# A change to a kernel

A Trainium2 kernel in raw Bass. Each change is traced through the code before it is run; then its result is given, and at the end why.

## The inputs

From the reference program:

~~~python
kernel_name = 'mk_seq_preln_d1_jaxref_r8_34f60e'
_drawn_inputs = setup_inputs
def setup_inputs(seed: int=0):
    np.random.seed(seed)
    _w = jnp.asarray
    def _L0_attn_setup():
        import jax, jax.numpy as jnp
        import numpy as np
        EPS = 1e-05
        NUM_HEADS = 16
        FEATURE_DIM = 16
        CHUNK = 64
        def _phi(x):
            f = x.shape[-1]
            return (x[..., :, None] * x[..., None, :]).reshape(*x.shape[:-1], f * f)
        key = jax.random.key(seed)
        ks = jax.random.split(key, 5)
        b, l, d = (4, 256, 128)
        h, f = (NUM_HEADS, FEATURE_DIM)
        hd = d // h
        scale = 0.02
        return {'hidden_states': jax.random.normal(ks[0], (b, l, d), jnp.float32), 'Wq': jax.random.normal(ks[1], (d, h * f), jnp.float32) * scale, 'Wk': jax.random.normal(ks[2], (d, h * f), jnp.float32) * scale, 'Wv': jax.random.normal(ks[3], (d, h * hd), jnp.float32) * scale, 'Wo': jax.random.normal(ks[4], (h * hd, d), jnp.float32) * scale}
    _L0_attn_in = _L0_attn_setup()
    def _L0_ffn_setup():
        import jax, jax.numpy as jnp
        import numpy as np
        B, S, D, E, K = (4, 256, 128, 8, 2)
        H = 4 * D
        key = jax.random.key(seed)
        ks = jax.random.split(key, 4)
        sc = lambda n: 1.0 / np.sqrt(n)
        return {'x': jax.random.normal(ks[0], (B, S, D), jnp.float32), 'gate_w': jax.random.normal(ks[1], (D, E), jnp.float32) * sc(D), 'gate_b': jnp.zeros((E,), jnp.float32), 'w1': jax.random.normal(ks[2], (E, D, H), jnp.float32) * sc(D), 'b1': jnp.zeros((E, H), jnp.float32), 'w2': jax.random.normal(ks[3], (E, H, D), jnp.float32) * sc(H), 'b2': jnp.zeros((E, D), jnp.float32)}
    _L0_ffn_in = _L0_ffn_setup()
    _d = {'L0_attn_hidden_states': _L0_attn_in['hidden_states'], 'L0_attn_Wq': _L0_attn_in['Wq'], 'L0_attn_Wk': _L0_attn_in['Wk'], 'L0_attn_Wv': _L0_attn_in['Wv'], 'L0_attn_Wo': _L0_attn_in['Wo'], 'L0_ffn_gate_w': _L0_ffn_in['gate_w'], 'L0_ffn_gate_b': _L0_ffn_in['gate_b'], 'L0_ffn_w1': _L0_ffn_in['w1'], 'L0_ffn_b1': _L0_ffn_in['b1'], 'L0_ffn_w2': _L0_ffn_in['w2'], 'L0_ffn_b2': _L0_ffn_in['b2']}
    _x0 = _d['L0_attn_hidden_states']
    _d['L0_attn_hidden_states'] = jax.random.normal(jax.random.fold_in(jax.random.key(seed), 1), (16, 256, 128), dtype=_x0.dtype)
    del _x0
    return _d
def setup_inputs(seed=0):
    import zlib
    import numpy as np
    out = dict(_drawn_inputs(seed))
    spreads = {'L0_ffn_gate_b': (0.0, 0.1), 'L0_ffn_b1': (0.0, 0.1), 'L0_ffn_b2': (0.0, 0.1)}
    factors = {}
    for name, (base, spread) in spreads.items():
        noise = np.random.default_rng([zlib.crc32(name.encode()), seed]).standard_normal(out[name].shape)
        drawn = base * np.exp(spread * noise) if base else spread * noise
        out[name] = jnp.asarray(drawn.astype(out[name].dtype))
    for name, factor in factors.items():
        out[name] = (out[name] * factor).astype(out[name].dtype)
    return out
~~~

## The kernel

This version passes the check below. Parts that the changes do not touch are left out, as marked.

~~~python
import numpy as np
import concourse.bass as bass
from concourse import mybir
from contextlib import ExitStack
def after(engine, semaphore, count):
    if not (isinstance(count, int) and count <= 0):
        engine.wait_ge(semaphore, count)
def attention_moe_kernel(nc, x, Wq, Wk, Wv, Wo, gate_w, gate_b, w1, b1, w2, b2, out):
    fp32 = mybir.dt.float32
    bf16 = mybir.dt.bfloat16
    i32 = mybir.dt.int32
    ALU = mybir.AluOpType
    ACT = mybir.ActivationFunctionType
    AX = mybir.AxisListType
    NB, L, D = x.shape
    P = 128
    NTK = L // P
    H, F, HD = 16, 16, 8
    E, _, FF = w1.shape
    FC = FF // P
    TOK = NB * L
    LN_EPS = 1e-5
    ATT_EPS = 1e-5
    TINY = 1e-30
    Q_SCALE = float(F) ** -0.5
    HG = P // F
    NG = H // HG
    GROUPS = 4
    GH = H // GROUPS
    STRIP = 32
    SUB = 16
    SW = L + P
    PAIR = 2
    NP = NB // PAIR
    PT = PAIR * NTK
    DE = D + E
    ROWW = D + 3
    MEAN, FACTOR, IDCOL = D, D + 1, D + 2
    REGION = TOK + P
    PADDED = REGION // P // 2 + 1
    NOWHERE = TOK
    TILES = TOK // P + E - 1
    XR, W1, Y, XWT = 12, 6, 4, 4
    PARTS = (0, TILES // 3, 2 * TILES // 3, TILES)
    SP_PARTS = (0, 3) + PARTS[1:]
    region = nc.dram_tensor("expert_rows", (E * REGION + P, ROWW), fp32, kind="Internal").ap()
    ctx = ExitStack()
    with ctx:
        def sb(name, shape, dt=fp32):
            return ctx.enter_context(nc.sbuf_tensor(name, shape, dt))
        def sem(name):
            return ctx.enter_context(nc.semaphore(name))
        wq_sb = sb("wq_sb", [P, H * F])
        wk_sb = sb("wk_sb", [P, H * F])
        wv_sb = sb("wv_sb", [P, DE])
        wo_sb = sb("wo_sb", [P, DE])
        woT = sb("woT", [P, D])
# ... lines 58 to 66 left out
        before = sb("before", [P, P], bf16)
        ones = sb("ones", [P, P], bf16)
        minus_half = sb("minus_half", [P, PAIR, NTK])
        parity_i = sb("parity_i", [P, 1], i32)
        parity = sb("parity", [P, 2])
        number1_i = sb("number1_i", [P, E], i32)
        number1 = sb("number1", [P, E])
        ties = sb("ties", [P, E, E])
        base = sb("base", [P, E])
        pad_rows = sb("pad_rows", [P, PADDED, ROWW])
        tile_i = sb("tile_i", [1, TILES], i32)
        tile_no = sb("tile_no", [1, TILES])
        rows = sb("rows", [P, NB, NTK, ROWW])
        stats1 = sb("stats1", [P, NB, NTK, 6])
        mv1 = sb("mv1", [P, NB, NTK, 2])
        ve1 = sb("ve1", [P, NB, NTK])
        rstd1 = sb("rstd1", [P, NB, NTK])
        std1 = sb("std1", [P, NB, NTK])
        xn = [sb(f"xn{i}", [P, NTK, D]) for i in range(2)]
        xnT = [sb(f"xnT{i}", [P, L]) for i in range(2)]
        q_sb = [sb(f"q_sb{i}", [P, NG * L]) for i in range(2)]
        k_sb = [[sb(f"k_sb{i}{r}", [P, NG * L]) for r in range(2)] for i in range(2)]
        v_ext = [sb(f"v_ext{i}", [P, NTK, 2, H // 2, STRIP]) for i in range(2)]
        scores = [sb(f"scores{g}", [P, GH, 3, P]) for g in range(GROUPS)]
        u_sb = sb("u_sb", [P, NG * L])
        den = sb("den", [P, NG * NTK, HG])
        rden = sb("rden", [P, NG * NTK, HG])
        o_sb = sb("o_sb", [P, NTK, NG, HG * HD])
        oT = sb("oT", [P, L])
        stats2 = sb("stats2", [P, NB, NTK, 6])
        ve2 = sb("ve2", [P, NB, NTK])
        rstd2 = sb("rstd2", [P, NB, NTK])
        raw_x = sb("raw_x", [P, NB, NTK, E])
# ... lines 100 to 134 left out
        xwT = [sb(f"xwT{i}", [P, P]) for i in range(XWT)]
        hT = [sb(f"hT{i}", [P, FF]) for i in range(2)]
        y_sb = [sb(f"y_sb{i}", [P, D]) for i in range(Y)]
        sc = ctx.enter_context(nc.psum_tensor("sc", [P, GH, 512], fp32))
        av, p5, p6, p7 = [ctx.enter_context(nc.psum_tensor(n, [P, 512], fp32)) for n in ("av", "p5", "p6", "p7")]
        projected = p7[:, 0:NTK * DE].rearrange("p (j d) -> p j d", j=NTK)
        counted = p7[:, NTK * DE:NTK * DE + (PT + 1) * E]
        up_bank = [[sc[:, 0, :], sc[:, 1, :]], [sc[:, 2, :], sc[:, 3, :]]]
        xw_bank = av[:, :]
        down_bank = [p5[:, :], p6[:, :]]
        attn_w = sem("attn_w")
        gate_in = sem("gate_in")
        bias_in = sem("bias_in")
# ... lines 148 to 150 left out
        pool_step = sem("pool_step")
        dve_const = sem("dve_const")
        gate_step = sem("gate_step")
        gate_made = sem("gate_made")
        x_in = [sem(f"x_in{b}") for b in range(NB)]
# ... lines 156 to 167 left out
        v_ready = sem("v_ready")
        scored = sem("scored")
        squared = sem("squared")
        masked = sem("masked")
# ... lines 172 to 204 left out
        b1_done = sem("b1_done")
        b1_ready = sem("b1_ready")
        down_done = sem("down_done")
        y_begun = sem("y_begun")
        y_ready = sem("y_ready")
        y_out = [sem(f"y_out{i}") for i in range(Y)]
        ATTN_WEIGHTS = 4 * 16
        MOE_WEIGHTS = 3 * 16
        PADS = 3 * 16
        CORE, LATE, TAIL, LOGITS, CHOICE, SEND = 1, 2, 3, 4, 5, 6
        PERIODS = range(-1, NB + SEND)
        def of(p, lag):
            return p - lag if 0 <= p - lag < NB else None
        def pair_of(p, lag):
            return (p - lag) // PAIR if 0 <= p - lag < NB and (p - lag) % PAIR == 0 else None
        def ln1_count(b):
            return b + 1 if b < PAIR else b // PAIR + PAIR
        def of_pair(t, k):
            return t[:, PAIR * k:PAIR * k + PAIR]
        def flat(ap):
            return ap.rearrange("p b j -> p (b j)")
        def numbers(engine, table, parts, t, most):
            end = parts[parts.index(t) + 1]
            return nc.values_load_multi_w_load_instructions(
                table[0:1, t:end], engines=[engine.engine], min_val=0, max_val=most,
                skip_runtime_bounds_check_because="the table's entries are clamped to that range")[1]
        def written(engine, t):
            if t >= 0:
                engine.wait_ge(y_out[t % Y], 16 * (t // Y + 1))
        block = ctx.enter_context(nc.Block())
        @block.sync
        def _(sp):
            def load_x(b):
                sp.dma_start(rows[:, b, :, 0:D], x[b].rearrange("(j p) d -> p j d", p=P)).then_inc(x_in[b], 16)
            load_x(0)
            for dst, src in ((wq_sb, Wq), (wk_sb, Wk)):
                sp.dma_start(dst[:, :], src).then_inc(attn_w, 16)
            load_x(1)
            sp.dma_start(gw_sb[:, :], gate_w).then_inc(gate_in, 16)
            sp.dma_start(wo_sb[:, 0:D], Wo).then_inc(attn_w, 16)
            sp.dma_start(wv_sb[:, 0:D], Wv).then_inc(attn_w, 16)
            for b in range(2, 6):
                load_x(b)
            sp.dma_start(gb_sb[:, :], gate_b.partition_broadcast(P)).then_inc(bias_in, 16)
            for b in range(6, NB):
                load_x(b)
            sp.dma_start(w2_sb[:, :].rearrange("p (e c n) -> p e c n", e=E, c=FC),
                         w2.rearrange("e (c f) n -> f e c n", c=FC)).then_inc(moe_w, 16)
            sp.dma_start(b1_rows[:, :], b1.rearrange("e (c f) -> (e c) f", f=P)).then_inc(moe_w, 16)
            sp.dma_start(b2_sb[:, :], b2.rearrange("e n -> (e n)").partition_broadcast(P)).then_inc(moe_w, 16)
            sp.wait_ge(pool_const, 1)
            regions = region[0:E * REGION, :].rearrange("(e r) w -> e r w", e=E)
            half = (PADDED - 1) * P
            for lo, n in ((0, PADDED - 1), (half, PADDED)):
                pads = regions[:, lo:lo + n * P, :].rearrange("e (p k) w -> p e (k w)", p=P)
                sp.dma_start(pads, pad_rows[:, 0:n, :].rearrange("p k w -> p (k w)").unsqueeze(1)
                             .broadcast_to([P, E, n * ROWW])).then_inc(pads_in, 16)
            sp.dma_start(region[E * REGION:E * REGION + P, :], pad_rows[:, 0, :]).then_inc(pads_in, 16)
            sp.wait_ge(table_ready, 1)
            for t in range(TILES):
                if t in SP_PARTS:
                    part = t
                    at_row = numbers(sp, row_i, SP_PARTS, t, E * REGION)
                    e = numbers(sp, expert_i, SP_PARTS, t, E - 1)
                if t == 0:
                    sp.wait_ge(rows_out, 16 * NB * NTK)
                written(sp, t - XR)
                sp.dma_start(xr[t % XR][:, :], region[bass.ds(at_row[t - part], P), :]).then_inc(xr_in[t % XR], 16)
                after(sp, up_done, t - W1 + 1)
                sp.dma_start(w1_t[t % W1][:, :], w1[bass.ds(e[t - part], 1)].rearrange("e d n -> d (e n)")
                             ).then_inc(w1_in[t % W1], 16)
            for t in range(TILES - Y, TILES):
                written(sp, t)
        @block.scalar
        def _(act):
            def copy_gate():
                act.wait_ge(gate_step, 1)
                nc.scalar.copy(wv_sb[:, D:DE], av[:, 0:E]).then_inc(gate_made, 1)
                act.wait_ge(gate_step, 2)
                nc.scalar.copy(woT[:, :], p7[:, 0:D]).then_inc(gate_made, 1)
            def copy_gated_output():
                act.wait_ge(gate_step, 3)
                nc.scalar.copy(wo_sb[:, D:DE], av[:, 0:E]).then_inc(gate_made, 1)
            def square(b, g):
                act.wait_ge(scored, GROUPS * b + g + 1)
                after(act, av_done, GROUPS * (b - 1) + g + 1)
                nc.scalar.activation(scores[g][:, :, :, :].rearrange("p c a t -> p c (a t)"), sc[:, :, 0:SW],
                                     ACT.Square, scale=Q_SCALE).then_inc(squared, 1)
            def exponent(k):
                act.wait_ge(shifted_ready, k + 1)
                after(act, onehot_ready, k)
                nc.scalar.activation(expo[:, :, :], shifted[:, :, :], ACT.Exp).then_inc(expo_ready, 1)
            def copy_xnT(b):
                act.wait_ge(tn_done, b + 1)
                after(act, v_done, b - 1)
                nc.scalar.copy(xnT[b % 2][:, :], p6[:, 0:L]).then_inc(xnT_ready, 1)
            def copy_q(b):
                act.wait_ge(q_done, b + 1)
                after(act, scored, GROUPS * (b - 1))
                nc.scalar.copy(q_sb[b % 2][:, :], p6[:, :]).then_inc(q_ready, 1)
            def copy_u(b):
                act.wait_ge(av_done, GROUPS * (b + 1))
                after(act, tu_done, b)
                nc.scalar.copy(u_sb[:, :], av[:, :]).then_inc(u_ready, 1)
            def copy_oT(b):
                act.wait_ge(to_done, b + 1)
                after(act, wo_done, b)
                nc.scalar.copy(oT[:, :], p7[:, 0:L]).then_inc(oT_ready, 1)
            copy_gate()
            copy_gated_output()
# ... lines 315 to 334 left out
            def copy_xwT(t):
                act.wait_ge(xwt_done, t + 1)
                after(act, up_done, t - XWT + 1)
                nc.scalar.copy(xwT[t % XWT][:, :], xw_bank[:, 0:P]).then_inc(xwT_ready, 1)
            def relu_low(t, e):
                act.wait_ge(up_done, t + 1)
                after(act, down_done, t - 1)
                for c in range(FC // 2):
                    ins = nc.scalar.activation(hT[t % 2][:, c * P:(c + 1) * P], up_bank[t % 2][0][:, c * P:(c + 1) * P],
                                               ACT.Relu, bias=b1_sb[:, bass.ds(e * FC + c, 1)])
                ins.then_inc(hT_low, 1)
            act.wait_ge(b1_done, 1)
            nc.scalar.copy(b1_sb[:, :], down_bank[0][:, 0:E * FC]).then_inc(b1_ready, 1)
            act.wait_ge(table_ready, 1)
            act.wait_ge(b1_ready, 1)
# ... lines 350 to 359 left out
        def _(pool):
            nc.gpsimd.memset(ident[:, :], 0.0)
            nc.gpsimd.memset(before[:, :], 1.0)
            nc.gpsimd.memset(ones[:, :], 1.0)
            nc.gpsimd.memset(minus_half[:, :, :], -0.5)
            nc.gpsimd.memset(ties[:, :, :], -TINY)
            nc.gpsimd.memset(base[:, :], -float(REGION))
            nc.gpsimd.iota(parity_i[:, :], pattern=[[0, 1]], base=0, channel_multiplier=1).then_inc(pool_step, 1)
            pool.wait_ge(pool_step, 1)
            nc.gpsimd.affine_select(out=ident[:, :], in_=ident[:, :], compare_op=ALU.not_equal, fill=1.0,
                                    base=0, pattern=[[-1, P]], channel_multiplier=1).then_inc(pool_step, 1)
            nc.gpsimd.affine_select(out=before[:, :], in_=before[:, :], compare_op=ALU.is_gt, fill=0.0,
                                    base=0, pattern=[[1, P]], channel_multiplier=-1)
            nc.gpsimd.affine_select(out=ties[:, :, :], in_=ties[:, :, :], compare_op=ALU.is_gt, fill=TINY,
                                    base=0, pattern=[[1, E], [-1, E]], channel_multiplier=0)
            nc.gpsimd.iota(number1_i[:, :], pattern=[[1, E]], base=1, channel_multiplier=0)
            nc.gpsimd.iota(tile_i[:, :], pattern=[[1, TILES]], base=0, channel_multiplier=0).then_inc(pool_step, 1)
            pool.wait_ge(pool_step, 3)
            nc.gpsimd.tensor_copy(number1[:, :], number1_i[:, :])
            nc.gpsimd.tensor_copy(tile_no[:, :], tile_i[:, :])
            def mask(b, g):
                pool.wait_ge(squared, GROUPS * b + g + 1)
                nc.gpsimd.affine_select(out=scores[g][:, :, 0:2, :], in_=scores[g][:, :, 0:2, :],
                                        compare_op=ALU.is_ge, fill=0.0, base=0,
                                        pattern=[[0, GH], [0, 2], [1, P]], channel_multiplier=-1).then_inc(masked, 1)
            def norm1_root(n, at):
                pool.wait_ge(ln1_stats, n)
                nc.gpsimd.tensor_scalar_add(ve1[:, at, :], mv1[:, at, :, 1], LN_EPS).then_inc(ln1_var, 1)
                pool.wait_ge(ln1_var, n)
                nc.gpsimd.tensor_tensor(rstd1[:, at, :], ve1[:, at, :], minus_half[:, 0:at.stop - at.start, :],
                                        ALU.pow).then_inc(ln1_rstd, 1)
            def norm2_root(k):
                pool.wait_ge(ln2_stats, PAIR * k + PAIR)
                nc.gpsimd.tensor_scalar_add(of_pair(ve2, k), of_pair(rows, k)[:, :, :, FACTOR],
                                            LN_EPS).then_inc(ln2_var, 1)
                pool.wait_ge(ln2_var, k + 1)
                nc.gpsimd.tensor_tensor(of_pair(rstd2, k), of_pair(ve2, k), minus_half[:, :, :],
                                        ALU.pow).then_inc(ln2_rstd, 1)
            def scatter(b):
                pool.wait_ge(slots_ready, b // PAIR + 1)
                if b == 0:
                    pool.wait_ge(pads_in, PADS)
                for j in range(NTK):
                    nc.gpsimd.indirect_dma_start(
                        out=region, out_offset=bass.IndirectOffsetOnAxis(ap=slot_i[:, b, j:j + 1], axis=0),
                        in_=rows[:, b, j, :], in_offset=None).then_inc(rows_out, 16)
            for b in range(PAIR):
                norm1_root(b + 1, slice(b, b + 1))
            nc.gpsimd.memset(pad_rows[:, :, :], 0.0)
            nc.gpsimd.iota(rows[:, :, :, IDCOL].bitcast(i32), pattern=[[L, NB], [P, NTK]], base=0,
                           channel_multiplier=1).then_inc(pool_step, 1)
            pool.wait_ge(pool_step, 4)
            nc.gpsimd.memset(pad_rows[:, :, IDCOL].bitcast(i32), NOWHERE).then_inc(pool_const, 1)
            for p in PERIODS:
                core, send, roots1, logits = of(p, CORE), of(p, SEND), pair_of(p, -3), pair_of(p, LOGITS)
                if core is not None:
                    mask(core, 0)
                if roots1 is not None and roots1 > 0:
# ... lines 418 to 428 left out
            for t in range(TILES):
                pool.wait_ge(y_ready, t + 1)
                nc.gpsimd.indirect_dma_start(
                    out=out.rearrange("b l d -> (b l) d"),
                    out_offset=bass.IndirectOffsetOnAxis(ap=xr[t % XR][:, IDCOL:IDCOL + 1].bitcast(i32), axis=0),
                    in_=y_sb[t % Y][:, :], in_offset=None,
                    bounds_check=TOK - 1, oob_is_err=False).then_inc(y_out[t % Y], 16)
        @block.vector
        def _(dve):
            def norm1_stats(batches, n):
                for b in batches:
                    dve.wait_ge(x_in[b], 16)
                    for j in range(NTK):
                        ins = nc.vector.bn_stats(stats1[:, b, j, :], rows[:, b, j, 0:D])
                ins.then_inc(ln1_step, 1)
                dve.wait_ge(ln1_step, n)
                for b in batches:
                    for j in range(NTK):
                        ins = nc.vector.bn_aggr(mv1[:, b, j, :], stats1[:, b, j, :])
                ins.then_inc(ln1_stats, 1)
            def norm1_apply(b):
                dve.wait_ge(ln1_rstd, ln1_count(b))
                after(dve, tn_done, b - 1)
                for j in range(NTK):
                    ins = nc.vector.tensor_scalar(xn[b % 2][:, j, :], rows[:, b, j, 0:D], mv1[:, b, j, 0:1],
                                                  rstd1[:, b, j:j + 1], ALU.subtract, ALU.mult)
                ins.then_inc(xn_ready, 1)
                nc.vector.tensor_tensor(std1[:, b, :], ve1[:, b, :], rstd1[:, b, :], ALU.mult)
            dve.wait_ge(pool_step, 1)
            nc.vector.tensor_single_scalar(parity_i[:, :], parity_i[:, :], F, op=ALU.bitwise_and).then_inc(dve_const, 1)
            dve.wait_ge(dve_const, 1)
            nc.vector.tensor_scalar(parity[:, 0:1], parity_i[:, :], 0.0, None, ALU.is_equal)
            nc.vector.tensor_scalar(parity[:, 1:2], parity_i[:, :], 0.0, None, ALU.is_gt)
            dve.wait_ge(pool_step, 2)
            nc.vector.tensor_scalar_add(centre[:, :], ident[:, :], -1.0 / D).then_inc(dve_const, 1)
            for b in range(PAIR):
                norm1_stats((b,), b + 1)
            nc.vector.memset(v_ext[0][:, :, :, :, :], 0.0)
            nc.vector.memset(onehot[:, :, :], 0.0).then_inc(dve_const, 1)
            norm1_apply(0)
            nc.vector.memset(v_ext[1][:, :, :, :, :], 0.0).then_inc(dve_const, 1)
            dve.wait_ge(dve_const, 4)
            for i in range(2):
                for r in range(2):
                    last = nc.vector.memset(v_ext[i][:, :, r, :, SUB * r + HD:SUB * r + HD + 1], 1.0)
            last.then_inc(dve_const, 1)
            dve.wait_ge(dve_const, 5)
            norm1_stats((2, 3), ln1_count(2))
            def part_k(b):
                dve.wait_ge(k_done, b + 1)
                after(dve, scored, GROUPS * (b - 1))
                for r in range(2):
                    ins = nc.vector.tensor_scalar(k_sb[b % 2][r][:, :], p5[:, :], parity[:, r:r + 1], None, ALU.mult)
                ins.then_inc(k_ready, 1)
            def place_v(b):
                dve.wait_ge(v_done, b + 1)
                after(dve, av_done, GROUPS * (b - 1))
                for r in range(2):
                    nc.vector.tensor_copy(
                        v_ext[b % 2][:, :, r, :, SUB * r:SUB * r + HD],
                        projected[:, :, 0:D].rearrange("p j (x r d) -> p j x r d", r=2, d=HD)[:, :, :, r, :])
                nc.vector.tensor_tensor(raw_x[:, b, :, :], projected[:, :, D:DE],
                                        std1[:, b, :].unsqueeze(2).broadcast_to([P, NTK, E]),
                                        ALU.mult).then_inc(v_ready, 1)
            def divide(b):
                dve.wait_ge(tu_done, b + 1)
                heads = p5[:, :].rearrange("p (j h w) -> p j h w", h=HG, w=SUB)
                nc.vector.tensor_scalar_add(den[:, :, :], heads[:, :, :, HD], ATT_EPS).then_inc(den_step, 1)
                dve.wait_ge(den_step, 2 * b + 1)
                nc.vector.reciprocal(rden[:, :, :], den[:, :, :]).then_inc(den_step, 1)
                dve.wait_ge(den_step, 2 * b + 2)
                after(dve, to_done, b)
                nc.vector.tensor_tensor(o_sb[:, :, :, :].rearrange("p j g (h d) -> p (j g) h d", d=HD),
                                        heads[:, :, :, 0:HD],
                                        rden[:, :, :].unsqueeze(3).broadcast_to([P, NG * NTK, HG, HD]),
                                        ALU.mult).then_inc(o_ready, 1)
            def residual(b):
                dve.wait_ge(wo_done, b + 1)
                nc.vector.tensor_tensor(rows[:, b, :, 0:D], projected[:, :, 0:D], rows[:, b, :, 0:D], ALU.add)
                dve.wait_ge(v_ready, b + 1)
                nc.vector.tensor_tensor(raw[:, b, :, :], projected[:, :, D:DE], raw_x[:, b, :, :],
                                        ALU.add).then_inc(x2_ready, 1)
                dve.wait_ge(x2_ready, b + 1)
                for j in range(NTK):
                    ins = nc.vector.bn_stats(stats2[:, b, j, :], rows[:, b, j, 0:D])
                ins.then_inc(ln2_step, 1)
                dve.wait_ge(ln2_step, b + 1)
                for j in range(NTK):
                    ins = nc.vector.bn_aggr(rows[:, b, j, MEAN:FACTOR + 1], stats2[:, b, j, :])
                ins.then_inc(ln2_stats, 1)
            def wide(ap):
                return ap.unsqueeze(2).broadcast_to([P, PT, E])
            def shared(ap):
                return ap.unsqueeze(1).broadcast_to([P, PT, E])
            def route_logits(k):
                def then(n, ins):
                    ins.then_inc(logit_step, 1)
                    dve.wait_ge(logit_step, 7 * k + n)
                dve.wait_ge(ln2_rstd, k + 1)
# ... lines 528 to 541 left out
            def route_choice(k):
                def then(n, ins):
                    ins.then_inc(route_step, 1)
                    dve.wait_ge(route_step, 5 * k + n)
                dve.wait_ge(expo_ready, k + 1)
# ... lines 547 to 557 left out
            def route_place(k):
                dve.wait_ge(prefix_done, k + 1)
                nc.vector.tensor_tensor(place[:, :, :], counted[:, 0:PT * E].rearrange("p (j e) -> p j e", j=PT),
                                        shared(base[:, :]), ALU.add).then_inc(place_step, 1)
                dve.wait_ge(place_step, 3 * k + 1)
                nc.vector.tensor_tensor(base[:, :], base[:, :], counted[:, PT * E:(PT + 1) * E],
                                        ALU.add).then_inc(counts_read, 1)
            def route_rows(k):
                def then(n, ins):
                    ins.then_inc(place_step, 1)
                    dve.wait_ge(place_step, 3 * k + n)
                then(2, nc.vector.tensor_tensor(picked[:, 1, :, :], onehot[:, PT:2 * PT, :], place[:, :, :], ALU.mult))
                then(3, nc.vector.reduce_sum(taken[:, :, :], picked[:, :, :, :], AX.X))
                nc.vector.tensor_tensor(of_pair(rows, k)[:, :, :, FACTOR],
                                        taken[:, 0, :].rearrange("p (b j) -> p b j", b=PAIR), of_pair(rstd2, k),
                                        ALU.mult)
                nc.vector.scalar_tensor_tensor(out=flat(of_pair(slot_i, k)), in0=chosen[:, :], scalar=float(REGION),
                                               in1=taken[:, 1, :], op0=ALU.mult, op1=ALU.add).then_inc(slots_ready, 1)
# ... lines 576 to 600 left out
            def tabled(ins):
                ts[0] += 1
                ins.then_inc(table_step, 1)
                dve.wait_ge(table_step, ts[0])
# ... lines 605 to 630 left out
            def normalise(t):
                dve.wait_ge(xr_in[t % XR], 16 * (t // XR + 1))
                after(dve, xwt_done, t - 1)
                nc.vector.tensor_scalar(xw[t % 2][:, :], xr[t % XR][:, 0:D], xr[t % XR][:, MEAN:MEAN + 1],
                                        xr[t % XR][:, FACTOR:FACTOR + 1], ALU.subtract, ALU.mult).then_inc(xw_ready, 1)
            def relu_high(t, e):
                dve.wait_ge(up_done, t + 1)
                after(dve, down_done, t - 1)
                for c in range(FC // 2, FC):
                    at = (c - FC // 2) * P
                    ins = nc.vector.tensor_scalar(hT[t % 2][:, c * P:(c + 1) * P], up_bank[t % 2][1][:, at:at + P],
                                                  b1_sb[:, bass.ds(e * FC + c, 1)], 0.0, ALU.add, ALU.max)
                ins.then_inc(hT_high, 1)
            def begin_y(t, e):
                written(dve, t - Y)
                nc.vector.tensor_tensor(y_sb[t % Y][:, :], xr[t % XR][:, 0:D], b2_sb[:, bass.ds(e * D, D)],
                                        ALU.add).then_inc(y_begun, 1)
            def end_y(t):
                dve.wait_ge(down_done, t + 1)
                dve.wait_ge(y_begun, t + 1)
                nc.vector.tensor_tensor(y_sb[t % Y][:, :], down_bank[t % 2][:, 0:D], y_sb[t % Y][:, :],
                                        ALU.add).then_inc(y_ready, 1)
# ... lines 653 to 666 left out
        def _(pe):
            def mm(o, l, r, start=True, stop=True):
                return nc.tensor.matmul(o, lhsT=l, rhs=r, start=start, stop=stop)
            def transpose(o, i):
                return nc.tensor.transpose(o, i, ident[:, :])
            def score_group(b, g):
                if g == 0:
                    pe.wait_ge(q_ready, b + 1)
                    pe.wait_ge(k_ready, b + 1)
                after(pe, squared, GROUPS * b + g)
                q, k, at = q_sb[b % 2], k_sb[b % 2][g % 2], (g // 2) * L
                for c in range(GH):
                    strip = slice(STRIP * c, STRIP * (c + 1))
                    mm(sc[:, c, P:SW], k[strip, at:at + P], q[strip, at:at + L])
                for c in range(GH):
                    strip = slice(STRIP * c, STRIP * (c + 1))
                    last = mm(sc[:, c, 0:P], k[strip, at + P:at + L], q[strip, at + P:at + L])
                last.then_inc(scored, 1)
            def weigh(b, g):
                gg, r = g // 2, g % 2
                pe.wait_ge(masked, GROUPS * b + g + 1)
                if g == 0:
                    pe.wait_ge(v_ready, b + 1)
                    after(pe, u_ready, b)
                v, half = v_ext[b % 2], gg * L
                for c in range(GH):
                    mm(av[STRIP * c:STRIP * (c + 1), half:half + L], v[:, 0, r, GH * gg + c, :],
                       scores[g][:, c, 1:3, :], start=r == 0, stop=False)
                for c in range(GH):
                    last = mm(av[STRIP * c:STRIP * (c + 1), half + P:half + L], v[:, 1, r, GH * gg + c, :],
                              scores[g][:, c, 0, :], start=False, stop=r == 1)
                last.then_inc(av_done, 1)
            def transpose_u(b):
                pe.wait_ge(u_ready, b + 1)
                after(pe, k_ready, min(b + 3, NB))
                for g in range(NG):
                    for j in range(NTK):
                        c = j * NG + g
                        last = transpose(p5[:, c * P:(c + 1) * P], u_sb[:, g * L + j * P:g * L + (j + 1) * P])
                last.then_inc(tu_done, 1)
            def transpose_xn(b):
                pe.wait_ge(xn_ready, b + 1)
                after(pe, q_ready, b)
                for j in range(NTK):
                    last = transpose(p6[:, j * P:(j + 1) * P], xn[b % 2][:, j, :])
                last.then_inc(tn_done, 1)
            def project_q(b):
                pe.wait_ge(xnT_ready, b + 1)
                for g in range(NG):
                    last = mm(p6[:, g * L:(g + 1) * L], wq_sb[:, g * P:(g + 1) * P], xnT[b % 2][:, :])
                last.then_inc(q_done, 1)
            def project_k(b):
                after(pe, o_ready, b - 2)
                for g in range(NG):
                    last = mm(p5[:, g * L:(g + 1) * L], wk_sb[:, g * P:(g + 1) * P], xnT[b % 2][:, :])
                last.then_inc(k_done, 1)
            def project_v(b):
                after(pe, x2_ready, b - 2)
                for j in range(NTK):
                    last = mm(projected[:, j, :], xnT[b % 2][:, j * P:(j + 1) * P], wv_sb[:, :])
                last.then_inc(v_done, 1)
            def transpose_o(b):
                pe.wait_ge(o_ready, b + 1)
                after(pe, x2_ready, b)
                after(pe, v_ready, min(b + 3, NB))
                after(pe, counts_read, (b + LATE - CHOICE) // PAIR + 1)
                for j in range(NTK):
                    last = transpose(p7[:, j * P:(j + 1) * P], o_sb[:, j, :, :].rearrange("p g n -> p (g n)"))
                last.then_inc(to_done, 1)
            def project_o(b):
                pe.wait_ge(oT_ready, b + 1)
                for j in range(NTK):
                    last = mm(projected[:, j, :], oT[:, j * P:(j + 1) * P], wo_sb[:, :])
                last.then_inc(wo_done, 1)
            def prefix(k):
                pe.wait_ge(onehot_ready, k + 1)
                pe.wait_ge(x2_ready, min(PAIR * k + CHOICE - TAIL + 1, NB))
                mm(counted, before[:, :], onehot[:, PT:2 * PT + 1, :], stop=False)
                for n in range(1, PT + 1):
                    last = mm(counted, ones[:, :], onehot[:, PT - n:2 * PT + 1 - n, :], start=False, stop=n == PT)
                last.then_inc(prefix_done, 1)
            def centre_gate():
                pe.wait_ge(gate_in, 16)
                mm(av[:, 0:E], centre[:, :], gw_sb[:, :]).then_inc(gate_step, 1)
                transpose(p7[:, 0:D], wo_sb[:, 0:D]).then_inc(gate_step, 1)
            def gate_output():
                pe.wait_ge(gate_made, 2)
                mm(av[:, 0:E], woT[:, :], wv_sb[:, D:DE]).then_inc(gate_step, 1)
            pe.wait_ge(dve_const, 2)
            pe.wait_ge(attn_w, ATTN_WEIGHTS)
            centre_gate()
            gate_output()
            pe.wait_ge(gate_made, 3)
            pe.wait_ge(dve_const, 5)
            for p in PERIODS:
                new, core, late, tail = of(p, 0), of(p, CORE), of(p, LATE), of(p, TAIL)
# ... lines 763 to 797 left out
            def transpose_xw(t):
                pe.wait_ge(xw_ready, t + 1)
                after(pe, xwT_ready, t)
                transpose(xw_bank[:, 0:P], xw[t % 2][:, :]).then_inc(xwt_done, 1)
            def go_up(t):
                pe.wait_ge(w1_in[t % W1], 16 * (t // W1 + 1))
                pe.wait_ge(xwT_ready, t + 1)
                after(pe, hT_low, t - 1)
                after(pe, hT_high, t - 1)
                for c in range(FC):
                    at = (c % (FC // 2)) * P
                    last = mm(up_bank[t % 2][c // (FC // 2)][:, at:at + P], w1_t[t % W1][:, c * P:(c + 1) * P],
                              xwT[t % XWT][:, :])
                last.then_inc(up_done, 1)
            def go_down(t, e):
                pe.wait_ge(hT_low, t + 1)
                pe.wait_ge(hT_high, t + 1)
                after(pe, y_ready, t - 1)
                if t == 0:
                    pe.wait_ge(b1_ready, 1)
                for c in range(FC):
                    last = mm(down_bank[t % 2][:, 0:D], hT[t % 2][:, c * P:(c + 1) * P],
                              w2_sb[:, bass.ds(e * (FC * D) + c * D, D)], start=c == 0, stop=c == FC - 1)
                last.then_inc(down_done, 1)
# ... lines 822 to 834 left out
_INS = ['L0_attn_hidden_states', 'L0_attn_Wq', 'L0_attn_Wk', 'L0_attn_Wv', 'L0_attn_Wo', 'L0_ffn_gate_w',
        'L0_ffn_gate_b', 'L0_ffn_w1', 'L0_ffn_b1', 'L0_ffn_w2', 'L0_ffn_b2']
def kernel(**inputs):
# ... lines 838 to 843 left out
    for name in _INS:
        a = _np.ascontiguousarray(inputs[name])
        arrays[f"in_{name}"] = a
        args.append(nc.dram_tensor(f"in_{name}", a.shape, _mybir.dt.from_np(a.dtype), kind="ExternalInput").ap())
    shape = inputs[_INS[0]].shape
    args.append(nc.dram_tensor("out_0", shape, _mybir.dt.float32, kind="ExternalOutput").ap())
# ... lines 850 to 853 left out
~~~

## The check

Each version is built for the chip and then run in the instruction-level simulator with its race detector on. The run must end, and the outputs must be finite and agree with the reference within bounds. A version can fail by a data race, a semaphore race, a deadlock, NaN or inf, wrong values, a read of memory that it has not written, or a refusal by the build. The simulator fills memory that was never written with NaN and refuses most reads of bytes that still belong to an earlier tile. The race detector takes semaphore waits and drains, with what follows from them, as order. Queue order serves between TensorE's matmuls and transposes, except in the row-tile case below; on another engine it does not order a compute instruction's write after an earlier compute instruction's read, whatever the distance. It also counts as data races, when nothing orders them, two engines on one PSUM bank and 32-partition quadrant, reads included; two matmuls from different row tiles of one tiling mode into one bank and quadrant; and two Pool instructions in which different Q7 cores both read or both write the same 16 partitions, the cores being counted from each operand's start partition. A wait on an engine's compute instruction covers its earlier compute instructions. Most reads of SBUF or PSUM bytes last written under another tensor's name are refused, padding included.

## Change 1, to the kernel above

~~~diff
--- before.py
+++ after.py
@@ -29,7 +29,12 @@
     GH = H // GROUPS
     STRIP = 32
     SUB = 16
-    SW = L + P
+    CHUNK = 64
+    NC = L // CHUNK
+    STAGES = (((0, 0, 4, 1), (2, 2, 1, 0)), ((1, 1, 3, 2), (3, 2, 2, 0)))
+    CUT = (0, 1)
+    SW = 5 * CHUNK
+    HW = H // 2 * HD
     PAIR = 2
     NP = NB // PAIR
     PT = PAIR * NTK
@@ -72,6 +77,7 @@
         number1_i = sb("number1_i", [P, E], i32)
         number1 = sb("number1", [P, E])
         ties = sb("ties", [P, E, E])
+        causal = sb("causal", [P, 2 * CHUNK])
         base = sb("base", [P, E])
         pad_rows = sb("pad_rows", [P, PADDED, ROWW])
         tile_i = sb("tile_i", [1, TILES], i32)
@@ -85,9 +91,9 @@
         xn = [sb(f"xn{i}", [P, NTK, D]) for i in range(2)]
         xnT = [sb(f"xnT{i}", [P, L]) for i in range(2)]
         q_sb = [sb(f"q_sb{i}", [P, NG * L]) for i in range(2)]
-        k_sb = [[sb(f"k_sb{i}{r}", [P, NG * L]) for r in range(2)] for i in range(2)]
-        v_ext = [sb(f"v_ext{i}", [P, NTK, 2, H // 2, STRIP]) for i in range(2)]
-        scores = [sb(f"scores{g}", [P, GH, 3, P]) for g in range(GROUPS)]
+        k_sb = [sb(f"k_sb{i}", [P, NG * NC, 2, CHUNK]) for i in range(2)]
+        v_ext = [sb(f"v_ext{i}", [P, NC, H // 2, STRIP]) for i in range(2)]
+        scores = [sb(f"scores{g}", [P, GH, SW]) for g in range(GROUPS)]
         u_sb = sb("u_sb", [P, NG * L])
         den = sb("den", [P, NG * NTK, HG])
         rden = sb("rden", [P, NG * NTK, HG])
@@ -138,7 +144,9 @@
         sc = ctx.enter_context(nc.psum_tensor("sc", [P, GH, 512], fp32))
         av, p5, p6, p7 = [ctx.enter_context(nc.psum_tensor(n, [P, 512], fp32)) for n in ("av", "p5", "p6", "p7")]
         projected = p7[:, 0:NTK * DE].rearrange("p (j d) -> p j d", j=NTK)
-        counted = p7[:, NTK * DE:NTK * DE + (PT + 1) * E]
+        VW = HW + E
+        values = p7[:, 0:NC * VW].rearrange("p (s d) -> p s d", s=NC)
+        counted = p7[:, NC * VW:NC * VW + (PT + 1) * E]
         up_bank = [[sc[:, 0, :], sc[:, 1, :]], [sc[:, 2, :], sc[:, 3, :]]]
         xw_bank = av[:, :]
         down_bank = [p5[:, :], p6[:, :]]
@@ -208,7 +216,7 @@
         y_begun = sem("y_begun")
         y_ready = sem("y_ready")
         y_out = [sem(f"y_out{i}") for i in range(Y)]
-        ATTN_WEIGHTS = 4 * 16
+        ATTN_WEIGHTS = 5 * 16
         MOE_WEIGHTS = 3 * 16
         PADS = 3 * 16
         CORE, LATE, TAIL, LOGITS, CHOICE, SEND = 1, 2, 3, 4, 5, 6
@@ -235,14 +243,19 @@
         @block.sync
         def _(sp):
             def load_x(b):
-                sp.dma_start(rows[:, b, :, 0:D], x[b].rearrange("(j p) d -> p j d", p=P)).then_inc(x_in[b], 16)
+                chunks = x[b].rearrange("(s p) d -> p s d", p=CHUNK)
+                sp.dma_start(rows[0:CHUNK, b, :, 0:D], chunks[:, 0:4:3, :]).then_inc(x_in[b], 16)
+                sp.dma_start(rows[CHUNK:P, b, :, 0:D], chunks[:, 1:3, :]).then_inc(x_in[b], 16)
             load_x(0)
             for dst, src in ((wq_sb, Wq), (wk_sb, Wk)):
                 sp.dma_start(dst[:, :], src).then_inc(attn_w, 16)
             load_x(1)
             sp.dma_start(gw_sb[:, :], gate_w).then_inc(gate_in, 16)
             sp.dma_start(wo_sb[:, 0:D], Wo).then_inc(attn_w, 16)
-            sp.dma_start(wv_sb[:, 0:D], Wv).then_inc(attn_w, 16)
+            heads = Wv.rearrange("p (h r d) -> p r h d", r=2, d=HD)
+            for r, at in ((0, 0), (1, VW)):
+                sp.dma_start(wv_sb[:, at:at + HW].rearrange("p (h d) -> p h d", d=HD), heads[:, r, :, :]
+                             ).then_inc(attn_w, 16)
             for b in range(2, 6):
                 load_x(b)
             sp.dma_start(gb_sb[:, :], gate_b.partition_broadcast(P)).then_inc(bias_in, 16)
@@ -279,7 +292,7 @@
         def _(act):
             def copy_gate():
                 act.wait_ge(gate_step, 1)
-                nc.scalar.copy(wv_sb[:, D:DE], av[:, 0:E]).then_inc(gate_made, 1)
+                nc.scalar.copy(wv_sb[:, HW:VW], av[:, 0:E]).then_inc(gate_made, 1)
                 act.wait_ge(gate_step, 2)
                 nc.scalar.copy(woT[:, :], p7[:, 0:D]).then_inc(gate_made, 1)
             def copy_gated_output():
@@ -288,7 +301,7 @@
             def square(b, g):
                 act.wait_ge(scored, GROUPS * b + g + 1)
                 after(act, av_done, GROUPS * (b - 1) + g + 1)
-                nc.scalar.activation(scores[g][:, :, :, :].rearrange("p c a t -> p c (a t)"), sc[:, :, 0:SW],
+                nc.scalar.activation(scores[g][:, :, :], sc[:, :, 0:SW],
                                      ACT.Square, scale=Q_SCALE).then_inc(squared, 1)
             def exponent(k):
                 act.wait_ge(shifted_ready, k + 1)
@@ -363,6 +376,7 @@
             nc.gpsimd.memset(ones[:, :], 1.0)
             nc.gpsimd.memset(minus_half[:, :, :], -0.5)
             nc.gpsimd.memset(ties[:, :, :], -TINY)
+            nc.gpsimd.memset(causal[:, :], 1.0)
             nc.gpsimd.memset(base[:, :], -float(REGION))
             nc.gpsimd.iota(parity_i[:, :], pattern=[[0, 1]], base=0, channel_multiplier=1).then_inc(pool_step, 1)
             pool.wait_ge(pool_step, 1)
@@ -376,12 +390,20 @@
             nc.gpsimd.iota(tile_i[:, :], pattern=[[1, TILES]], base=0, channel_multiplier=0).then_inc(pool_step, 1)
             pool.wait_ge(pool_step, 3)
             nc.gpsimd.tensor_copy(number1[:, :], number1_i[:, :])
-            nc.gpsimd.tensor_copy(tile_no[:, :], tile_i[:, :])
+            nc.gpsimd.tensor_copy(tile_no[:, :], tile_i[:, :]).then_inc(pool_step, 1)
+            for half in range(2):
+                part, far = slice(half * CHUNK, (half + 1) * CHUNK), 1 - half
+                pool.wait_ge(pool_step, 4 + half)
+                nc.gpsimd.affine_select(out=causal[part, :], in_=causal[part, :], compare_op=ALU.is_ge, fill=0.0,
+                                        base=0, pattern=[[0, 2], [1, CHUNK]], channel_multiplier=-1)
+                nc.gpsimd.iota(rows[part, :, :, IDCOL].bitcast(i32), pattern=[[L, NB], [(1 + 2 * far) * CHUNK, NTK]],
+                               base=half * CHUNK, channel_multiplier=1).then_inc(pool_step, 1)
+            pool.wait_ge(pool_step, 6)
             def mask(b, g):
                 pool.wait_ge(squared, GROUPS * b + g + 1)
-                nc.gpsimd.affine_select(out=scores[g][:, :, 0:2, :], in_=scores[g][:, :, 0:2, :],
-                                        compare_op=ALU.is_ge, fill=0.0, base=0,
-                                        pattern=[[0, GH], [0, 2], [1, P]], channel_multiplier=-1).then_inc(masked, 1)
+                cut = scores[g][:, :, CUT[g % 2] * CHUNK:(CUT[g % 2] + 2) * CHUNK]
+                nc.gpsimd.tensor_tensor(cut, cut, causal[:, :].unsqueeze(1).broadcast_to([P, GH, 2 * CHUNK]),
+                                        ALU.mult).then_inc(masked, 1)
             def norm1_root(n, at):
                 pool.wait_ge(ln1_stats, n)
                 nc.gpsimd.tensor_scalar_add(ve1[:, at, :], mv1[:, at, :, 1], LN_EPS).then_inc(ln1_var, 1)
@@ -405,10 +427,8 @@
                         in_=rows[:, b, j, :], in_offset=None).then_inc(rows_out, 16)
             for b in range(PAIR):
                 norm1_root(b + 1, slice(b, b + 1))
-            nc.gpsimd.memset(pad_rows[:, :, :], 0.0)
-            nc.gpsimd.iota(rows[:, :, :, IDCOL].bitcast(i32), pattern=[[L, NB], [P, NTK]], base=0,
-                           channel_multiplier=1).then_inc(pool_step, 1)
-            pool.wait_ge(pool_step, 4)
+            nc.gpsimd.memset(pad_rows[:, :, :], 0.0).then_inc(pool_step, 1)
+            pool.wait_ge(pool_step, 7)
             nc.gpsimd.memset(pad_rows[:, :, IDCOL].bitcast(i32), NOWHERE).then_inc(pool_const, 1)
             for p in PERIODS:
                 core, send, roots1, logits = of(p, CORE), of(p, SEND), pair_of(p, -3), pair_of(p, LOGITS)
@@ -437,7 +457,7 @@
         def _(dve):
             def norm1_stats(batches, n):
                 for b in batches:
-                    dve.wait_ge(x_in[b], 16)
+                    dve.wait_ge(x_in[b], 32)
                     for j in range(NTK):
                         ins = nc.vector.bn_stats(stats1[:, b, j, :], rows[:, b, j, 0:D])
                 ins.then_inc(ln1_step, 1)
@@ -463,14 +483,15 @@
             nc.vector.tensor_scalar_add(centre[:, :], ident[:, :], -1.0 / D).then_inc(dve_const, 1)
             for b in range(PAIR):
                 norm1_stats((b,), b + 1)
-            nc.vector.memset(v_ext[0][:, :, :, :, :], 0.0)
+            nc.vector.memset(v_ext[0][:, :, :, :], 0.0)
             nc.vector.memset(onehot[:, :, :], 0.0).then_inc(dve_const, 1)
             norm1_apply(0)
-            nc.vector.memset(v_ext[1][:, :, :, :, :], 0.0).then_inc(dve_const, 1)
+            nc.vector.memset(v_ext[1][:, :, :, :], 0.0).then_inc(dve_const, 1)
             dve.wait_ge(dve_const, 4)
             for i in range(2):
                 for r in range(2):
-                    last = nc.vector.memset(v_ext[i][:, :, r, :, SUB * r + HD:SUB * r + HD + 1], 1.0)
+                    last = nc.vector.memset(v_ext[i][r * CHUNK:(r + 1) * CHUNK, :, :, SUB * r + HD:SUB * r + HD + 1],
+                                            1.0)
             last.then_inc(dve_const, 1)
             dve.wait_ge(dve_const, 5)
             norm1_stats((2, 3), ln1_count(2))
@@ -478,18 +499,20 @@
                 dve.wait_ge(k_done, b + 1)
                 after(dve, scored, GROUPS * (b - 1))
                 for r in range(2):
-                    ins = nc.vector.tensor_scalar(k_sb[b % 2][r][:, :], p5[:, :], parity[:, r:r + 1], None, ALU.mult)
+                    ins = nc.vector.tensor_scalar(k_sb[b % 2][:, :, r, :], p5[:, :].rearrange("p (s k) -> p s k", k=CHUNK),
+                                                  parity[:, r:r + 1], None, ALU.mult)
                 ins.then_inc(k_ready, 1)
             def place_v(b):
                 dve.wait_ge(v_done, b + 1)
                 after(dve, av_done, GROUPS * (b - 1))
                 for r in range(2):
+                    part, gate = slice(r * CHUNK, (r + 1) * CHUNK), HW * (1 - r)
                     nc.vector.tensor_copy(
-                        v_ext[b % 2][:, :, r, :, SUB * r:SUB * r + HD],
-                        projected[:, :, 0:D].rearrange("p j (x r d) -> p j x r d", r=2, d=HD)[:, :, :, r, :])
-                nc.vector.tensor_tensor(raw_x[:, b, :, :], projected[:, :, D:DE],
-                                        std1[:, b, :].unsqueeze(2).broadcast_to([P, NTK, E]),
-                                        ALU.mult).then_inc(v_ready, 1)
+                        v_ext[b % 2][part, :, :, SUB * r:SUB * r + HD],
+                        values[part, :, E * r:E * r + HW].rearrange("p s (h d) -> p s h d", d=HD))
+                    ins = nc.vector.tensor_tensor(raw_x[part, b, :, :], values[part, r:NC:2, gate:gate + E],
+                                                  std1[part, b, :].unsqueeze(2).broadcast_to([CHUNK, NTK, E]), ALU.mult)
+                ins.then_inc(v_ready, 1)
             def divide(b):
                 dve.wait_ge(tu_done, b + 1)
                 heads = p5[:, :].rearrange("p (j h w) -> p j h w", h=HG, w=SUB)
@@ -674,27 +697,25 @@
                     pe.wait_ge(q_ready, b + 1)
                     pe.wait_ge(k_ready, b + 1)
                 after(pe, squared, GROUPS * b + g)
-                q, k, at = q_sb[b % 2], k_sb[b % 2][g % 2], (g // 2) * L
-                for c in range(GH):
-                    strip = slice(STRIP * c, STRIP * (c + 1))
-                    mm(sc[:, c, P:SW], k[strip, at:at + P], q[strip, at:at + L])
-                for c in range(GH):
-                    strip = slice(STRIP * c, STRIP * (c + 1))
-                    last = mm(sc[:, c, 0:P], k[strip, at + P:at + L], q[strip, at + P:at + L])
+                q, k, half = q_sb[b % 2], k_sb[b % 2], g // 2
+                for s, query, n, at in STAGES[g % 2]:
+                    for c in range(GH):
+                        strip = slice(STRIP * c, STRIP * (c + 1))
+                        lo = half * L + query * CHUNK
+                        last = mm(sc[:, c, at * CHUNK:(at + n) * CHUNK],
+                                  k[strip, half * NC + s, :, :].rearrange("p r k -> p (r k)"), q[strip, lo:lo + n * CHUNK])
                 last.then_inc(scored, 1)
             def weigh(b, g):
-                gg, r = g // 2, g % 2
+                half = g // 2
                 pe.wait_ge(masked, GROUPS * b + g + 1)
                 if g == 0:
                     pe.wait_ge(v_ready, b + 1)
                     after(pe, u_ready, b)
-                v, half = v_ext[b % 2], gg * L
-                for c in range(GH):
-                    mm(av[STRIP * c:STRIP * (c + 1), half:half + L], v[:, 0, r, GH * gg + c, :],
-                       scores[g][:, c, 1:3, :], start=r == 0, stop=False)
-                for c in range(GH):
-                    last = mm(av[STRIP * c:STRIP * (c + 1), half + P:half + L], v[:, 1, r, GH * gg + c, :],
-                              scores[g][:, c, 0, :], start=False, stop=r == 1)
+                for s, query, n, at in STAGES[g % 2]:
+                    for c in range(GH):
+                        lo = half * L + query * CHUNK
+                        last = mm(av[STRIP * c:STRIP * (c + 1), lo:lo + n * CHUNK], v_ext[b % 2][:, s, GH * half + c, :],
+                                  scores[g][:, c, at * CHUNK:(at + n) * CHUNK], start=(s == 0), stop=(s == NC - 1))
                 last.then_inc(av_done, 1)
             def transpose_u(b):
                 pe.wait_ge(u_ready, b + 1)
@@ -722,8 +743,12 @@
                 last.then_inc(k_done, 1)
             def project_v(b):
                 after(pe, x2_ready, b - 2)
-                for j in range(NTK):
-                    last = mm(projected[:, j, :], xnT[b % 2][:, j * P:(j + 1) * P], wv_sb[:, :])
+                for s in range(NC):
+                    for r in range(2):
+                        lo, n = (HW + E * (1 - s % 2), HW + E * (s % 2)) if r else (0, HW + E * (1 - s % 2))
+                        at = VW - n if r else 0
+                        last = mm(values[r * CHUNK:(r + 1) * CHUNK, s, at:at + n],
+                                  xnT[b % 2][:, s * CHUNK:(s + 1) * CHUNK], wv_sb[:, lo:lo + n])
                 last.then_inc(v_done, 1)
             def transpose_o(b):
                 pe.wait_ge(o_ready, b + 1)
@@ -751,7 +776,7 @@
                 transpose(p7[:, 0:D], wo_sb[:, 0:D]).then_inc(gate_step, 1)
             def gate_output():
                 pe.wait_ge(gate_made, 2)
-                mm(av[:, 0:E], woT[:, :], wv_sb[:, D:DE]).then_inc(gate_step, 1)
+                mm(av[:, 0:E], woT[:, :], wv_sb[:, HW:VW]).then_inc(gate_step, 1)
             pe.wait_ge(dve_const, 2)
             pe.wait_ge(attn_w, ATTN_WEIGHTS)
             centre_gate()
~~~

### Trace

1. Hunks in order.
- Constants: CHUNK=64, NC=4, STAGES, CUT, SW=320, HW=64.
- New `causal`; reshaped `k_sb`, `v_ext`, `scores`.
- PSUM p7: VW=72, `values` in columns 0..288, `counted` moved to 288..328.
- ATTN_WEIGHTS becomes 80. `load_x` is two DMAs, `Wv` is two DMAs, `copy_gate` writes `wv_sb[:, 64:72]`.
- `square` takes 320 columns.
- Pool: `causal` memset and select, id iota by halves, new pool_step counts, `mask` as a multiply.
- Vector: x_in wait of 32, v_ext memsets, `part_k`, `place_v`.
- TensorE: `score_group`, `weigh`, `project_v`, `gate_output`.

2. Token order. `chunks[:, 0:4:3, :]` gives chunks 0 and 3 to partitions 0..63 (j=0,1); `chunks[:, 1:3, :]` gives chunks 1 and 2 to partitions 64..127. After transposition the column blocks s=0,1,2,3 hold real chunks 0,1,3,2. Each x_in[b] gets 32, and `norm1_stats` waits for 32, the full total, so both DMAs have landed.

3. Do the ids follow? Half 0: far=1, step 192, base 0, giving p and p+192. Half 1: far=0, step 64, base 64, giving 64+p and 128+p. These are chunks 0,3 and 1,2, provided p counts from the operand's first partition. `causal` with base 0 on partitions 64..127 rests on the same counting, so the two agree with each other. The Trainium skill does not say how the channel index is counted. The patterns have NB*NTK and 2*64=128 elements, matching the outputs' sizes.

4. Does STAGES cover the causal pairs? Even g: s=0 with blocks 0..3; s=2 (real 3) with block 2 only (real 3). Odd g: s=1 with blocks 1..3; s=3 (real 2) with blocks 2,3 (real 3,2). That is 4+1+3+2=10 pairs, the lower triangle. Columns: even writes 64..320 and 0..64; odd writes 128..320 and 0..128. All 320 read by `square` are written.

5. Diagonals. Even: at=0 is (2,2) and at=1 is (0,0); CUT 0 gives columns 0..128. Odd: (3,3) is at 1 and (1,1) at 2; CUT 1 gives 64..192. Block (3,2), at 0, is unmasked, rightly since real query 3 is later than key 2. `causal` repeats i >= p within each half.

6. Score operands. `k_sb[:, :, r, :]` is [128,8,64] and takes p5 in the same shape; index `half*NC+s` matches p5 column half*256+64s. The stationary slice is 32 by 128: columns 0..63 even head, 64..127 odd. Each strip c, a row tile, writes only bank c of `sc`, so no bank is shared by row tiles. The wait on squared 4b+g remains ahead of the write.

7. `weigh`. v_ext partitions 0..63 hold the even head in columns 0..7 and a one in 8; 64..127 hold the odd head in 16..23 and a one in 24; the rest is zero. The product over 128 partitions puts each head in its own rows of strip c, as `divide` reads (w 0..7, 8). Does accumulation hold? g=0: s=0 starts over 256 columns, s=2 adds on 128..192. g=1: s=1 adds on 64..256, s=3 on 128..256. g=2 starts half 1 and clears the bits of the whole bank on the quadrants; the Trainium skill's PSUM page says bits and not data are cleared, and half 0 takes no more additions if the groups come in order (callers left out, unchanged). Columns 0..64 never see stop; that page reports that last_mm has no observable effect.

8. `project_v`. s=0: r=0 takes wv 0..72 into values 0..72; r=1 takes 72..136 into 8..72. s=1: r=0 takes 0..64 into 0..64; r=1 takes 64..136 into 0..72, gate first. s=2,3 repeat this. M=64 starts at partition 0 or 64 with all 128 rows, so these are column tiles of one row tile. `place_v` r=0 reads heads 0..64 and gate 64..72 for s=0,2; r=1 reads heads 8..72 and gate 0..8 for s=1,3. Every read element is written; the unwritten corners (partitions 0..63, odd s, 64..72; partitions 64..127, even s, 0..8) are not read. Gate row [part, j] is s=2j+r, which agrees with `rows`. `v_ready` sits on the last instruction and covers the earlier three.

9. wv_sb layout. DMAs fill 0..64 and 72..136, the copy fills 64..72: disjoint. DMA count for attn_w is wq, wk, wo and two of wv: 5*16=80. `gate_output` reads 64:72 after gate_made 2; project_v follows gate_made 3.

10. Is p7 crowded? 288+40=328, below 512. `projected` (272) and transposes (256) stay below 288. All accesses still share one bank, so PE must stay behind the DVE and ACT reads: those waits (x2_ready, v_ready, counts_read and, for ACT, oT_ready and gate_made) are untouched, no wait was removed, and the increments still sit on the last reader.

11. Pool semaphore. parity 1, ident 2, tile_i 3, tile_no copy 4, half 0 iota 5, half 1 iota 6, pad memset 7. Pool waits 3, 4, 5, 6, 7 in turn; DVE waits 1 and 2. Readers of number1 and tile_no are left out; the old 4 came after those copies and the new 4 is on the second one, so a wait for 4 still covers both.

12. Do Q7 cores clash? Counting from partition 64, core 0 serves 64..79 in half 1, whereas core 4 served it earlier. Full-height instructions finish before wait 4; half 0 has the usual mapping; half 1 begins after wait 5, and wait 6 precedes `norm1_root`. The select in half 1 has its iota behind it with the same mapping, and the increment covers both. The `causal` memset precedes the parity iota, which wait 1 covers.

13. `mask` multiplies [128,4,128] in place by a step-0 broadcast, all SBUF, after squared. `causal` is complete after wait 6. Masked values are finite, so times zero they give zero. Its masked increment is kept.

14. v_ext ones: zero memsets end at dve_const 3 and 4, wait 4 precedes the half-height memsets, and the fifth increment is waited for. Starts 0 and 64 with 64 partitions. Later `place_v` never touches columns 8 or 24.

15. Space: k_sb and v_ext keep 2048+2048 and 2*1024 elements; scores lose 64*4*4 elements, 4096 bytes; causal adds 512. The total falls.

16. Downstream: u, o, the residual and `rows` keep the position order, and the output scatter goes by IDCOL, so the permutation is undone. Slot order within an expert does not matter to the result.

17. No fault was found. The riskiest new access is the half-height Pool work on partitions 64..127, closed by `pool.wait_ge(pool_step, 4 + half)` and the wait for 6; what remains open is the select's two-dimension pattern on a flat operand and its channel origin. A pass is expected.

Verdict before the run: it passes the check (chance of passing: 84 in 100).

### Result

The version passed the check. It also gave the right result on a Trainium2 chip.

## Why change 1 passed

A near version failed with a data race:

~~~text
RaceCondition: Serialization hazard (Pool instruction with Q7 core 4 writing SBUF partitions 64-79 then Pool instruction with Q7 core 0 writing SBUF partitions 64-79): the earlier instruction is Pool instruction #24 and engine Pool is only synchronized with Pool instructions through #22 when the current instruction issues; two Q7 cores both reading, or both writing, the same 16 SBUF partitions at the same time can corrupt data and hang the Pool engine (seen on trn2 hardware). Make the Pool engine wait for the earlier instruction's completion before it issues the current one.
Earlier instruction:
[cut]
~~~

From that version to this one (the hunks that bear on the fault; 2 others are left out):

~~~diff
--- before.py
+++ after.py
@@ -389,15 +391,18 @@
             pool.wait_ge(pool_step, 3)
             nc.gpsimd.tensor_copy(number1[:, :], number1_i[:, :])
-            nc.gpsimd.tensor_copy(tile_no[:, :], tile_i[:, :])
+            nc.gpsimd.tensor_copy(tile_no[:, :], tile_i[:, :]).then_inc(pool_step, 1)
+            for half in range(2):
+                part, far = slice(half * CHUNK, (half + 1) * CHUNK), 1 - half
+                pool.wait_ge(pool_step, 4 + half)
+                nc.gpsimd.affine_select(out=causal[part, :], in_=causal[part, :], compare_op=ALU.is_ge, fill=0.0,
+                                        base=0, pattern=[[0, 2], [1, CHUNK]], channel_multiplier=-1)
+                nc.gpsimd.iota(rows[part, :, :, IDCOL].bitcast(i32), pattern=[[L, NB], [(1 + 2 * far) * CHUNK, NTK]],
+                               base=half * CHUNK, channel_multiplier=1).then_inc(pool_step, 1)
+            pool.wait_ge(pool_step, 6)
             def mask(b, g):
                 pool.wait_ge(squared, GROUPS * b + g + 1)
-                at = CUT[g % 2] * CHUNK
-                for half in range(2):
-                    part = slice(half * CHUNK, (half + 1) * CHUNK)
-                    ins = nc.gpsimd.affine_select(out=scores[g][part, :, at:at + 2 * CHUNK],
-                                                  in_=scores[g][part, :, at:at + 2 * CHUNK],
-                                                  compare_op=ALU.is_ge, fill=0.0, base=0,
-                                                  pattern=[[0, GH], [0, 2], [1, CHUNK]], channel_multiplier=-1)
-                ins.then_inc(masked, 1)
+                cut = scores[g][:, :, CUT[g % 2] * CHUNK:(CUT[g % 2] + 2) * CHUNK]
+                nc.gpsimd.tensor_tensor(cut, cut, causal[:, :].unsqueeze(1).broadcast_to([P, GH, 2 * CHUNK]),
+                                        ALU.mult).then_inc(masked, 1)
             def norm1_root(n, at):
                 pool.wait_ge(ln1_stats, n)
@@ -423,10 +428,6 @@
             for b in range(PAIR):
                 norm1_root(b + 1, slice(b, b + 1))
-            nc.gpsimd.memset(pad_rows[:, :, :], 0.0)
-            nc.gpsimd.iota(rows[0:CHUNK, :, :, IDCOL].bitcast(i32), pattern=[[L, NB], [3 * CHUNK, NTK]], base=0,
-                           channel_multiplier=1)
-            nc.gpsimd.iota(rows[CHUNK:P, :, :, IDCOL].bitcast(i32), pattern=[[L, NB], [CHUNK, NTK]], base=CHUNK,
-                           channel_multiplier=1).then_inc(pool_step, 1)
-            pool.wait_ge(pool_step, 4)
+            nc.gpsimd.memset(pad_rows[:, :, :], 0.0).then_inc(pool_step, 1)
+            pool.wait_ge(pool_step, 7)
             nc.gpsimd.memset(pad_rows[:, :, IDCOL].bitcast(i32), NOWHERE).then_inc(pool_const, 1)
             for p in PERIODS:
~~~

The easiest place to break was Pool work on half the partitions. The settled rule is that Q7 cores are counted from an operand's start partition. An instruction on `slice(64, 128)` therefore gives partitions 64-79 to core 0, while a full-height one gives them to core 4. The message states the hazard: two cores both writing the same 16 partitions, with no Pool wait between.

The near version ran `nc.gpsimd.iota(rows[CHUNK:P, ...` after the full-height `norm1_root` work and `memset(pad_rows...)`, with only the iota on `rows[0:CHUNK, ...` between. No wait covered the last `norm1_root` instruction or the memset. That is likely the reported pair, core 4 then core 0; the message names only Pool instruction #24. Its `mask` also issued a half-height `affine_select` for every group, the same pattern in a loop (not run past the first report).

Here all half-height work sits in one set-up loop. `pool.wait_ge(pool_step, 4 + half)` is 4 on the first trip, and the fourth increment is on the `tile_no` copy, so every earlier full-height instruction is complete. `pool.wait_ge(pool_step, 6)` completes both halves before full-height work resumes. `mask` is now a full-height `tensor_tensor` with `causal`, so cores 0 to 7 keep their usual partitions. The halves use cores 0-3 on disjoint partitions and cannot clash with each other.

The trace in hindsight. The forecast was right. Step 12 decided it: it found core 0 on 64..79 where core 4 had served, and closed it with waits 4 and 6, which is the near version's failure.

Step 15 is false: "k_sb and v_ext keep 2048+2048"; `k_sb` holds 2*8*2*64 = 2048 elements in all. Its conclusion stands, since `scores` loses 4096 bytes and `causal` adds 512.

Step 11 is incomplete in "Pool waits 3, 4, 5, 6, 7 in turn"; Pool also waits for 1 first. Step 7 is incomplete in "Columns 0..64 never see stop"; in each half, columns 64..128 do not see it either, since only s=3 sets stop and it writes 128..256.

The channel origin left open in steps 3 and 17 is settled by the right values, in the simulator and on the chip: it counts from the operand's first partition. The flat two-dimension pattern is settled too. Steps 7 and 11 leaned on left-out callers and readers.

To carry over. When a change makes a Pool instruction start at a partition other than 0, recount its Q7 cores from that start and check that a Pool completion wait or an explicit Pool drain separates it from full-height Pool work on both sides.
